# A change to a kernel

A Trainium2 kernel in raw Bass. Each change is traced through the code before it is run; then its result is given, and at the end why.

## The inputs

From the reference program:

~~~python
kernel_name = 'mk_cond_resid_d1_seqx_r2_c23976'
_drawn_inputs = setup_inputs
def setup_inputs(seed: int=0):
    np.random.seed(seed)
    _w = jnp.asarray
    def _rec_inputs():
        import jax
        import jax.numpy as jnp
        _rk = jax.random.key(seed)
        x = -0.0003929 + 0.9999 * jax.random.normal(jax.random.fold_in(_rk, 1), (8, 512, 512), jnp.float32)
        _lenS = 512 - jax.random.randint(jax.random.fold_in(_rk, 7), (8,), 0, max(1, 512 // 4) + 1, jnp.int32)
        _lenS2 = 512 - jax.random.randint(jax.random.fold_in(_rk, 8), (8,), 0, max(1, 512 // 4) + 1, jnp.int32)
        itok_B_0_2 = jax.random.randint(jax.random.fold_in(_rk, 11), (8,), 0, 3, jnp.int32)
        return (x, itok_B_0_2)
    x, itok_B_0_2 = _rec_inputs()
    def _L0_cond_setup():
        import jax, jax.numpy as jnp
        import numpy as np
        D_MODEL = 512
        D_FF = 2048
        N_EXPERTS = 5
        BATCH = 8
        SEQ = 1024
        def _gated_ffn(x, wi0, wi1, wo):
            g = jax.nn.gelu(x @ wi0, approximate=True)
            l = x @ wi1
            return g * l @ wo
        key = jax.random.key(seed)
        ks = jax.random.split(key, 12)
        s = 0.02
        inp = {'hidden_states': jax.random.normal(ks[0], (BATCH, SEQ, D_MODEL), jnp.float32), 'type_label': jax.random.randint(ks[1], (BATCH,), 0, N_EXPERTS, jnp.int32), 'Wi0': jax.random.normal(ks[2], (N_EXPERTS, D_MODEL, D_FF), jnp.float32) * s, 'Wi1': jax.random.normal(ks[3], (N_EXPERTS, D_MODEL, D_FF), jnp.float32) * s, 'Wo': jax.random.normal(ks[4], (N_EXPERTS, D_FF, D_MODEL), jnp.float32) * s, 'sWi0': jax.random.normal(ks[5], (D_MODEL, D_FF), jnp.float32) * s, 'sWi1': jax.random.normal(ks[6], (D_MODEL, D_FF), jnp.float32) * s, 'sWo': jax.random.normal(ks[7], (D_FF, D_MODEL), jnp.float32) * s, 'g0': jax.random.normal(ks[8], (2 * D_MODEL, D_MODEL), jnp.float32) * s, 'g1': jax.random.normal(ks[9], (D_MODEL, 2), jnp.float32) * s}
        return inp
    _L0_cond_all = _L0_cond_setup()
    _L0_cond_in = {k: v for k, v in _L0_cond_all.items() if k in ('Wi0', 'Wi1', 'Wo', 'sWi0', 'sWi1', 'sWo', 'g0', 'g1')}
    del _L0_cond_all
    return {'x': x, 'itok_B_0_2': itok_B_0_2, 'L0_cond_Wi0': _L0_cond_in['Wi0'], 'L0_cond_Wi1': _L0_cond_in['Wi1'], 'L0_cond_Wo': _L0_cond_in['Wo'], 'L0_cond_sWi0': _L0_cond_in['sWi0'], 'L0_cond_sWi1': _L0_cond_in['sWi1'], 'L0_cond_sWo': _L0_cond_in['sWo'], 'L0_cond_g0': _L0_cond_in['g0'], 'L0_cond_g1': _L0_cond_in['g1']}
def setup_inputs(seed=0):
    import zlib
    import numpy as np
    out = dict(_drawn_inputs(seed))
    spreads = {}
    factors = {'L0_cond_g0': 8.0, 'L0_cond_g1': 8.0}
    for name, (base, spread) in spreads.items():
        noise = np.random.default_rng([zlib.crc32(name.encode()), seed]).standard_normal(out[name].shape)
        drawn = base * np.exp(spread * noise) if base else spread * noise
        out[name] = jnp.asarray(drawn.astype(out[name].dtype))
    for name, factor in factors.items():
        out[name] = (out[name] * factor).astype(out[name].dtype)
    return out
~~~

## The kernel

This version passes the check below. Parts that the changes do not touch are left out, as marked.

~~~python
from contextlib import ExitStack
import concourse.bass as bass
from concourse import mybir
F32 = mybir.dt.float32
F32R = mybir.dt.float32r
I32 = mybir.dt.int32
ALU = mybir.AluOpType
ACT = mybir.ActivationFunctionType
AX = mybir.AxisListType
RADD = bass.bass_isa.ReduceOp.add
P = 128
HALF = 256
IDLE_MATMULS = 20
HI, LO = 0, 1
EXPERT, SHARED = 0, 1
GATE, LIN = 0, 1
P5, P1, P6, P2, P7, P3, P4 = range(7)
PRODUCTS = 7
# ... lines 19 to 21 left out
STEPS = 8
PAIR_STEPS = 3 * STEPS
PAIR_TURNS = 4 * STEPS
# ... lines 25 to 43 left out
def gelus(t):
    pair, q = divmod(t, PAIR_TURNS)
    wide = min(max(q - WIDE0, 0), 2 * STEPS)
    return 3 * (pair * PAIR_STEPS + q - wide + (wide + 1) // 2)
def products(t):
    pair, q = divmod(t, PAIR_TURNS)
    wide = min(max(q - WIDE0, 0), 2 * STEPS)
    return 3 * (pair * PAIR_STEPS + q - wide + wide // 2)
def a_splits(m, g):
    return 5 if m == 0 else m * 3 + (g + 4)
def x_splits(b, g):
    return 8 if b == 0 else b * 3 + (g + 6)
def build(nc, x_cols, x_rows, labels, experts, shared, g0_rows, g1_rows, out):
    BATCH, _, KC, TOK = x_cols.shape
    N_EXPERTS, CHUNKS, _, CHUNK_W = experts.shape
    D = KC * P
    MC = TOK // P
    WI = 2 * D
    NC = g0_rows.shape[1]
    PAIRS = BATCH // 2
    N_STEPS = PAIRS * PAIR_STEPS
    N_TURNS = PAIRS * PAIR_TURNS
    PAIR_ADDS = 2 * STEPS * MC
    assert CHUNK_W == WI + D and KC == 4 and MC == 4 and TOK == 2 * HALF and CHUNKS == 2 * STEPS and BATCH % 2 == 0
    with ExitStack() as ctx:
        def sb(name, shape, dt=F32):
            return ctx.enter_context(nc.sbuf_tensor(name, shape, dt))
        def sem(name):
            return ctx.enter_context(nc.semaphore(name))
        a_src = [sb(f"a_src{s}", [P, PRODUCTS, 2, 2, P]) for s in range(2)]
        a_op = [sb(f"a{p}", [P, PRODUCTS, 2, 2, P], F32R) for p in "hl"]
        raw_wo = sb("raw_wo", [P, 2, D])
        wo = [[sb(f"wo{s}{p}", [P, 2, D], F32R) for p in "hl"] for s in range(2)]
# ... lines 77 to 80 left out
        p5 = sb("p5", [P, 2, HALF])
        hs = [sb(f"hid{p}", [P, 2, 2, TOK], F32R) for p in "hl"]
        s_out = sb("s_out", [P, 2, MC, D])
        g0_sb = sb("g0_sb", [P, NC, D])
        g1_sb = sb("g1_sb", [P, 2, NC])
        gate_row = sb("gate_row", [P, 2, D])
        gate_sum = sb("gate_sum", [P, 2, NC])
        logit_prod = sb("logit_prod", [P, 2, NC])
# ... lines 89 to 95 left out
        gate_w = sb("gate_w", [P, 2])
        idle = sb("idle", [P, D], mybir.dt.bfloat16)
        labels_sb = sb("labels_sb", [1, BATCH], I32)
        x_res = g0_sb
        gate_prod = lin[:, 0, :, :].rearrange("p f t -> p (f t)")
# ... lines 101 to 107 stand in the diff
        ps_pv = ctx.enter_context(nc.psum_tensor("ps_pv", [P, 2, 512], F32))
        ps_p5, ps_v = ps_pv[:, 0, :], ps_pv[:, 1, :]
        ps_c11 = bank("ps_c11")
        ps_c21 = bank("ps_c21")
        ps_outs = ctx.enter_context(nc.psum_tensor("ps_outs", [P, MC, 512], F32))
        ps_out = [ps_outs[:, m, :] for m in range(MC)]
        def halves(ps):
            return ps.rearrange("p (a t) -> p a t", a=2)
        w_loaded = [sem(f"w_loaded{s}") for s in range(2)]
        wo_loaded = sem("wo_loaded")
        first_a = {i: sem(f"first_a{i}") for i in (P7, P2, P4)}
        first_a11 = [sem(f"first_a11_{a}") for a in (GATE, LIN)]
        first_b = {i: sem(f"first_b{i}") for i in (P1, P7, P2, P3)}
        x_loaded = sem("x_loaded")
        labels_loaded = sem("labels_loaded")
        gate_weights_loaded = sem("gate_weights_loaded")
        x_res_loaded = sem("x_res_loaded")
        last_rows_loaded = sem("last_rows_loaded")
# ... lines 126 to 130 left out
        a_ready = sem("a_ready")
        x_hi_done = sem("x_hi_done")
        x_ready = sem("x_ready")
        wo_hi_done = sem("wo_hi_done")
        wo_ready = sem("wo_ready")
        direct_done = sem("direct_done")
        p_done = [sem(f"p_done{i}") for i in range(PRODUCTS)]
        p1_copied = sem("p1_copied")
        p5_saved = sem("p5_saved")
        v_copied = sem("v_copied")
# ... lines 141 to 143 left out
        gelu_done = sem("gelu_done")
        product_done = sem("product_done")
        hid_hi_done = sem("hid_hi_done")
        hid_ready = sem("hid_ready")
# ... lines 148 to 150 left out
        row_spread = sem("row_spread")
        gate_prod_done = sem("gate_prod_done")
# ... lines 153 to 171 left out
        A_PLACE = {(0, 0): P1, (0, 1): P2, (1, 0): P7, (1, 1): P4}
        B_PLACE = {(0, 0): P1, (0, 1): P7, (1, 0): P2, (1, 1): P3}
        @block.sync
        def _(sp):
            label = {}
            def read_label(b):
                label[b] = sp.value_load(labels_sb[0:1, bass.ds(b, 1)], min_val=0, max_val=N_EXPERTS - 1)
            def chunk(n, i):
                pair, q = divmod(n, PAIR_STEPS)
                c = 2 * (q % STEPS) + i
                if is_wide(n):
                    return shared[c]
                return experts[bass.ds(label[2 * pair + (1 if q >= STEPS else 0)], 1), c].rearrange("e p w -> (e p) w")
            def load_a(n, i, j, done):
                sp.dma_start(a_src[n % 2][:, A_PLACE[i, j], :, :, :],
                             chunk(n, i)[:, 0:WI].rearrange("p (a k f) -> p a k f", a=2, k=KC)
# ... lines 188 to 194 stand in the diff
            def load_gate(net):
                sp.dma_start(g0_sb[:, :, :], g0_rows[:, :, net, :]).then_inc(gate_weights_loaded, 16)
            def load_rows(b):
                sp.dma_start(x_res[:, :, :], x_rows[bass.ds(b, 1)].rearrange("b p m d -> (b p) m d")
                             ).then_inc(x_res_loaded, 16)
            def load_last_rows():
                sp.wait_ge(x_ready, x_splits(BATCH - 1, 2))
                for to, (m0, m1) in zip(last_rows, LAST_ROWS):
                    sp.dma_start(to, x_rows[BATCH - 1][:, m0:m1, :]).then_inc(last_rows_loaded, 16)
            def store(b):
                sp.dma_start(out[bass.ds(b, 1)].rearrange("b p m d -> (b p) m d"), s_out[:, b % 2, :, :]
                             ).then_inc(out_stored, 16)
            def first_loads():
                sp.dma_start(labels_sb[:, :], labels).then_inc(labels_loaded, 16)
                load_b(x_cols[0], 0, 0, first_b[B_PLACE[0, 0]])
                load_b(x_cols[0], 1, 0, first_b[B_PLACE[1, 0]])
                sp.wait_ge(labels_loaded, 16)
# ... lines 212 to 223 left out
                load_wo(0)
# ... lines 225 to 228 left out
            def next_a(n):
                if n + 2 < N_STEPS:
                    done = w_loaded[n % 2]
                    sp.wait_ge(a_ready, a_splits(n, 0))
                    load_a(n + 2, 0, 0, done)
                    load_a(n + 2, 0, 1, done)
                    sp.wait_ge(a_ready, a_splits(n, 1))
                    load_a(n + 2, 1, 0, done)
# ... lines 237 to 243 stand in the diff
                last = b == BATCH - 1
                if b == 0:
                    first_loads()
                elif b % 2 == 1 and not last:
                    read_label(b + 1)
                for c in range(STEPS):
                    next_a(n0 + c)
                    if c == 1 and b > 0:
                        sp.wait_ge(gate_prod_done, (b - 1) * 2 * NC + NC)
                        load_gate(EXPERT)
# ... lines 254 to 259 stand in the diff
                    if c == 3 and b == 0:
                        sp.dma_start(g1_sb[:, :, :], g1_rows).then_inc(gate_weights_loaded, 16)
                        load_gate(SHARED)
                    if c == 5:
                        if b == 0:
                            sp.wait_ge(x_ready, x_splits(0, 2))
                        else:
                            sp.wait_ge(mixed, b * 2)
                        if not last:
                            next_x(b + 1)
                        if b > 0:
                            store(b - 1)
# ... lines 272 to 278 stand in the diff
                for c in range(STEPS):
                    next_a(n0 + c)
                    next_wo(n0 + c)
            schedule(expert_pass, shared_pass)
            for m in range(MC):
                sp.wait_ge(last_mixed, m + 1)
                sp.dma_start(out[BATCH - 1, :, m, :], s_out[:, 1, m, :]).then_inc(out_stored, 16)
            sp.wait_ge(out_stored, 16 * (BATCH - 1 + MC))
        @block.tensor
        def _(pe):
            def product(i, j, h, ps, start):
                for a in (GATE, LIN):
                    for k in range(2):
                        for q, (ap, xp) in enumerate(PASSES):
                            mm = nc.tensor.matmul(ps[:, a * HALF:(a + 1) * HALF], a_op[ap][:, i, a, k, :],
                                                  x_op[xp][:, j, k, h, :],
                                                  start=(start and a == 0 and k == 0 and q == 0),
                                                  stop=(a == 1 and k == 1 and q == 2), skip_group_check=True)
                return mm
# ... lines 298 to 313 left out
            def direct(i, j, ps, start, order, columns=(GATE, LIN)):
                for q, (ap, xp, ready) in enumerate(order):
                    for done, count in ready:
                        pe.wait_ge(done, count)
# ... lines 318 to 324 left out
            def first_step():
# ... lines 326 to 328 left out
                direct(P2, P2, ps_c11, False, [(HI, HI, [(a_hi_done, 3), (x_hi_done, 2)]), (HI, LO, [(x_ready, 2)]),
                                               (LO, HI, [(a_ready, 3)])]).then_inc(direct_done, 1)
# ... lines 331 to 337 left out
                product(P4, P3, 0, ps_out[1], False).then_inc(direct_done, 1)
            def c11_taken(t):
                if is_gate(t):
                    pe.wait_ge(gelu_done, gelus(t) + 1)
                else:
                    pe.wait_ge(product_done, products(t) + 1)
            def expert_tile(m, b, n):
                c = n % STEPS
                start = c == 0
                if c == 0 and b == BATCH - 1:
                    pe.wait_ge(negative_copied, m + 1)
                    start = False
                elif c == 0 and b % 2 == 1:
                    pe.wait_ge(added, (b // 2 + 1) * PAIR_ADDS - MC + (m + 1))
                elif c == 0 and b > 0:
                    pe.wait_ge(out_copied, (b - 1) * MC + (m + 1))
                down(m, n % 2, start, c == STEPS - 1, hidden_of[0]).then_inc(down_done, 1)
# ... lines 355 to 361 left out
            def expert_step(n, c, b):
                t = first_turn(n)
                h = b % 2
                def operands(i):
                    if i in (P1, P7, P4):
                        pe.wait_ge(a_ready, 6 if n == 1 and i == P1 else a_splits(n, (P1, P7, P4).index(i)))
                    if n == 1 and i == P6:
                        pe.wait_ge(a_ready, a_splits(1, 0))
                    if n > 1 and c == 0 and i == P1:
                        pe.wait_ge(x_ready, x_splits(b, 2))
                    if n == 1 and i in (P5, P6, P7, P4):
                        pe.wait_ge(x_ready, {P5: 5, P6: 6, P7: 7, P4: 8}[i])
                operands(P1)
                c11_taken(t - 1)
                product(P1, P1, h, ps_c11, True).then_inc(p_done[P1], 1)
                operands(P5)
                if n > 1:
                    pe.wait_ge(c12_done, t - 1)
                product(P5, P5, h, ps_p5, True).then_inc(p_done[P5], 1)
# ... lines 381 to 388 stand in the diff
                product(P7, P7, h, ps_v, False).then_inc(p_done[P7], 1)
                product(P3, P3, h, ps_p5, False).then_inc(p_done[P3], 1)
                pe.wait_ge(hid_ready, n)
                pe.wait_ge(wo_ready, n)
# ... lines 393 to 396 left out
                else:
                    if n == 1:
                        pe.wait_ge(product_done, 2)
                    of = b - 1 if c == 0 else b
                    for m in range(MC):
                        expert_tile(m, of, n - 1)
                operands(P4)
                pe.wait_ge(u_copied, t)
                product(P4, P4, h, ps_c21, False).then_inc(p_done[P4], 1)
            def shared_turn(n, c, b, a):
                t = first_turn(n) + a
                if a == GATE:
                    pe.wait_ge(a_ready, a_splits(n, 0))
# ... lines 410 to 412 left out
                wide_product(P1, a, ps_c11[:, :], True).then_inc(p_done[P1], 1)
                pe.wait_ge(c12_done, t - 1)
                wide_product(P5, a, ps_p5, True).then_inc(p_done[P5], 1)
                pe.wait_ge(p1_copied, t)
                wide_product(P6, a, ps_v, False).then_inc(p_done[P6], 1)
                wide_product(P2, a, ps_c11[:, :], False).then_inc(p_done[P2], 1)
                if a == GATE:
                    pe.wait_ge(a_ready, a_splits(n, 1))
                pe.wait_ge(v_copied, t)
                wide_product(P7, a, ps_v, False).then_inc(p_done[P7], 1)
                wide_product(P3, a, ps_p5, False).then_inc(p_done[P3], 1)
                if a == (GATE if c > 0 else LIN):
                    pe.wait_ge(hid_ready, n)
                    pe.wait_ge(wo_ready, n)
                for m in range(MC):
                    if c > 0:
                        shared_tile(m, a, b, n - 1)
                    elif a == LIN:
                        expert_tile(m, b, n - 1)
                if a == GATE:
                    pe.wait_ge(a_ready, a_splits(n, 2))
# ... lines 434 to 440 stand in the diff
                    shared_turn(n0 + c, c, b, GATE)
                    shared_turn(n0 + c, c, b, LIN)
            pe.wait_ge(idle_ready, 1)
            for i in range(IDLE_MATMULS):
                nc.tensor.matmul(ps_v, idle[:, 0:P], idle[:, :], start=True, stop=True)
# ... lines 446 to 463 stand in the diff
            for m in range(2, MC):
                expert_tile(m, b, n - 1)
            pe.wait_ge(hid_ready, N_STEPS + 2)
            for m in range(2, MC):
                down(m, 1, False, True, last_hs).then_inc(last_down_done, 1)
        @block.scalar
        def _(sc):
            def a_hi(m, g):
                if m == 1:
                    sc.wait_ge(direct_done, 4)
                else:
                    sc.wait_ge(p_done[LAST_OF[g]], last_turn(m - 1))
                sc.wait_ge(sums_done, m * 3 - (1 if g == 0 else 0))
                i, j = GROUPS[g]
                nc.scalar.copy(a_op[HI][:, i:j, :, :, :], a_src[m % 2][:, i:j, :, :, :]).then_inc(a_hi_done, 1)
            def x_hi(b, g, t):
                if t > 0:
                    sc.wait_ge(p_done[P4], t)
                sc.wait_ge(x_sums_done, b * 4 + (3 if g == 0 else 4))
                i, j = GROUPS[g]
                nc.scalar.copy(x_op[HI][:, i:j, :, b % 2, :], x_src[:, i:j, :, :]).then_inc(x_hi_done, 1)
            def first_a_hi(i):
                sc.wait_ge(first_a[i], 16)
                nc.scalar.copy(a_op[HI][:, i, :, :, :], a_src[0][:, i, :, :, :]).then_inc(a_hi_done, 1)
            def second_a_hi(i):
                sc.wait_ge(direct_done, 2)
                sc.wait_ge(sums_done, i // 2 + 1)
                nc.scalar.copy(a_op[HI][:, i:i + 2, :, :, :], a_src[1][:, i:i + 2, :, :, :]).then_inc(a_hi_done, 1)
            def first_x_hi(i):
                if i in first_b:
                    sc.wait_ge(first_b[i], 16)
                nc.scalar.copy(x_op[HI][:, i, :, 0, :], x_src[:, i, :, :]).then_inc(x_hi_done, 1)
            def wo_hi(n):
# ... lines 497 to 503 stand in the diff
                    sc.wait_ge(down_done, downs(down_turn(n - 1)))
                if is_wide(n):
                    nc.scalar.copy(hs[HI][:, :, :, :], act[:, :, :, :]).then_inc(hid_hi_done, 1)
                else:
# ... lines 508 to 514 stand in the diff
            def c21_gelu(t):
                if is_lin(t):
                    return
                if t > 0:
                    sc.wait_ge(p_done[P4], t)
                if is_gate(t):
                    gelu(act[:, :, 1, 0:HALF], halves(ps_c21[:, :]))
                else:
                    gelu(act[:, GATE, 1, 0:HALF], ps_c21[:, 0:HALF])
            def c21_taken(t):
                if is_gate(t):
                    sc.wait_ge(gelu_done, gelus(t) + 3)
                else:
                    sc.wait_ge(product_done, products(t) + 3)
# ... lines 529 to 545 stand in the diff
            def negative(m):
                sc.wait_ge(added, PAIRS * PAIR_ADDS - MC + (m + 1))
                nc.scalar.activation(ps_out[m], s_out[:, 1, m, :], ACT.Copy, scale=-1.0).then_inc(negative_copied, 1)
            def copies_out(b, t):
                sc.wait_ge(x_ready, x_splits(b + 1, 2))
                for m in range(MC):
                    copy_out(m, b, t)
            def first_step():
                sc.wait_ge(idle_ready, 1)
                nc.scalar.activation(exp_warm[:, :], idle[:, 0:1], ACT.Gelu_apprx_tanh)
                for i in (P1, P2):
                    first_x_hi(i)
                for a in (GATE, LIN):
                    sc.wait_ge(first_a11[a], 16)
                    nc.scalar.copy(a_op[HI][:, P1, a, :, :], a_src[0][:, P1, a, :, :]).then_inc(a_hi_done, 1)
# ... lines 561 to 567 left out
                for i, done in ((P5, 1), (P6, 2)):
                    sc.wait_ge(x_sums_done, done)
# ... lines 570 to 575 left out
            def copy_p1(t):
                sc.wait_ge(p_done[P1], t)
                if t > 1:
                    sc.wait_ge(c22_done, t - 1)
                    sc.wait_ge(c12_done, t - 1)
                nc.scalar.copy(ps_v, ps_c11[:, :]).then_inc(p1_copied, 1)
            def save_p5(t):
                sc.wait_ge(p_done[P5], t)
                nc.scalar.copy(p5[:, :, :], halves(ps_p5)).then_inc(p5_saved, 1)
            def copy_v(t):
                sc.wait_ge(p_done[P6], t)
                sc.wait_ge(p5_saved, t)
                nc.scalar.copy(ps_p5, ps_v).then_inc(v_copied, 1)
            def copy_u(t):
                sc.wait_ge(p_done[P7], t)
                c21_taken(t - 1)
# ... lines 592 to 603 stand in the diff
                    sc.wait_ge(x_sums_done, 4)
                    nc.scalar.copy(x_op[HI][:, P7, :, 0, :], x_src[:, P7, :, :]).then_inc(x_hi_done, 1)
                    save_p5(t)
                else:
                    hid_hi(n - 1)
                    save_p5(t)
                copy_v(t)
                if n == 1:
                    hid_hi(0)
# ... lines 613 to 621 stand in the diff
                if new_x and c == STEPS - 1:
                    x_hi(b + 1, 1, t0)
                    x_hi(b + 1, 2, t0)
                sc.wait_ge(p_done[P2], t)
                if is_wide(n - 1):
                    sc.wait_ge(hid_ready, n)
                gelu(act[:, GATE, 0, 0:HALF], ps_c11[:, 0:HALF])
                copy_u(t)
                a_hi(n + 1, 0)
                sc.wait_ge(c22_done, t)
                sc.wait_ge(c12_done, t)
                gelu(act[:, GATE, :, HALF:TOK], act[:, GATE, :, HALF:TOK])
                if new_x and c == STEPS - 2:
# ... lines 635 to 641 left out
            def shared_gate(n, c, b):
# ... lines 643 to 649 left out
                sc.wait_ge(p_done[P2], t)
                sc.wait_ge(hid_ready, n)
# ... lines 652 to 685 left out
        def _(dve):
            def lo(to, of, hi, done):
                nc.vector.tensor_tensor(to, of, hi.bitcast(F32), ALU.subtract).then_inc(done, 1)
            def weight_sums(m, i):
# ... lines 690 to 694 left out
                if i == 0:
                    dve.wait_ge(w_loaded[s], (m + 1) // 2 * 64)
                    nc.vector.tensor_tensor(at(P5), at(P7), at(P4), ALU.add).then_inc(sums_done, 1)
# ... lines 698 to 701 left out
                else:
                    dve.wait_ge(sums_done, m * 3 - 1)
                    nc.vector.tensor_tensor(at(P3), at(P2), at(P6), ALU.subtract).then_inc(sums_done, 1)
            def a_lo(m, g):
                dve.wait_ge(a_hi_done, a_splits(m, g))
                i, j = GROUPS[g]
                lo(a_op[LO][:, i:j, :, :, :], a_src[m % 2][:, i:j, :, :, :], a_op[HI][:, i:j, :, :, :], a_ready)
            def x_lo(b, g):
# ... lines 710 to 712 left out
                lo(x_op[LO][:, i:j, :, h, :], x_src[:, i:j, :, :], x_op[HI][:, i:j, :, h, :], x_ready)
            def first_a_lo(i, count):
                dve.wait_ge(a_hi_done, count)
                lo(a_op[LO][:, i, :, :, :], a_src[0][:, i, :, :, :], a_op[HI][:, i, :, :, :], a_ready)
            def second_a_lo(i, count):
                dve.wait_ge(a_hi_done, count)
                lo(a_op[LO][:, i:i + 2, :, :, :], a_src[1][:, i:i + 2, :, :, :], a_op[HI][:, i:i + 2, :, :, :],
                   a_ready)
            def first_x_lo(i, count):
                dve.wait_ge(x_hi_done, count)
                lo(x_op[LO][:, i, :, 0, :], x_src[:, i, :, :], x_op[HI][:, i, :, 0, :], x_ready)
            def difference(i, one, other):
                nc.vector.tensor_tensor(x_src[:, i, :, :], x_src[:, one, :, :], x_src[:, other, :, :], ALU.subtract
# ... lines 726 to 732 stand in the diff
                    lo(hs[LO][:, :, :, :], act[:, :, :, :], hs[HI][:, :, :, :], hid_ready)
                else:
                    lo(hs[LO][:, 0, :, :], act[:, LIN, :, :], hs[HI][:, 0, :, :], hid_ready)
            def last_hid_lo(t0, t1, count):
                dve.wait_ge(hid_hi_done, count)
                lo(last_hs[LO][:, :, t0:t1], act[:, LIN, :, t0:t1], last_hs[HI][:, :, t0:t1], hid_ready)
            def c11_product(t):
                if is_lin(t):
                    dve.wait_ge(gelu_done, gelus(t - 1) + 1)
                    dve.wait_ge(p_done[P2], t)
                    nc.vector.tensor_tensor(act[:, :, 0, 0:HALF], act[:, :, 0, 0:HALF], halves(ps_c11[:, :]), ALU.mult
                                            ).then_inc(product_done, 1)
                else:
                    dve.wait_ge(gelu_done, gelus(t) + 1)
                    nc.vector.tensor_tensor(act[:, LIN, 0, 0:HALF], act[:, GATE, 0, 0:HALF], ps_c11[:, HALF:2 * HALF],
                                            ALU.mult).then_inc(product_done, 1)
            def c21_product(t):
                if is_gate(t):
                    return
                if is_lin(t):
                    dve.wait_ge(gelu_done, gelus(t))
                    dve.wait_ge(p_done[P4], t)
                    nc.vector.tensor_tensor(act[:, :, 1, 0:HALF], act[:, :, 1, 0:HALF], halves(ps_c21[:, :]), ALU.mult
                                            ).then_inc(product_done, 1)
                else:
                    dve.wait_ge(gelu_done, gelus(t) + 3)
                    nc.vector.tensor_tensor(act[:, LIN, 1, 0:HALF], act[:, GATE, 1, 0:HALF], ps_c21[:, HALF:2 * HALF],
                                            ALU.mult).then_inc(product_done, 1)
            def rows_and_shared():
                dve.wait_ge(last_rows_loaded, 32)
                dve.wait_ge(added, PAIRS * PAIR_ADDS)
                for rows, (m0, m1) in zip(last_rows, LAST_ROWS):
                    nc.vector.tensor_tensor(rows, rows, s_out[:, 1, m0:m1, :], ALU.add).then_inc(rows_added, 1)
            def last_row():
                dve.wait_ge(last_down_done, 1)
                nc.vector.tensor_tensor(e_out[0:1, 0, :], ps_outs[0:1, 0, :], s_out[0:1, 1, 0, :], ALU.add
                                        ).then_inc(out_copied, 1)
            def c22(t, to):
                dve.wait_ge(u_copied, t)
                dve.wait_ge(p5_saved, t)
                nc.vector.tensor_tensor(to, halves(ps_v), p5[:, :, :], ALU.add).then_inc(c22_done, 1)
            def c12(t, to):
                dve.wait_ge(p_done[P3], t)
                nc.vector.tensor_tensor(to, halves(ps_p5), p5[:, :, :], ALU.add).then_inc(c12_done, 1)
            def add_tile(m, h, b, n, t, skip):
# ... lines 778 to 783 left out
                else:
                    dve.wait_ge(added, b // 2 * PAIR_ADDS + (n % STEPS * 2 + h - 2) * MC + (m + 1))
                    nc.vector.tensor_tensor(to, to, ps_out[m], ALU.add).then_inc(added, 1)
            def first_step():
# ... lines 788 to 801 left out
                first_x_lo(P5, 5)
                first_x_lo(P6, 6)
                dve.wait_ge(x_sums_done, 2)
                difference(P4, P2, P6)
                weight_sums(1, 0)
                weight_sums(1, 1)
                second_a_lo(P5, 6)
                second_a_lo(P6, 7)
                dve.wait_ge(gelu_done, 2)
                nc.vector.tensor_tensor(act[:, LIN, :, HALF:TOK], act[:, GATE, :, HALF:TOK], ps_outs[:, 0:2, HALF:2 * HALF],
                                        ALU.mult).then_inc(product_done, 1)
                weight_sums(1, 2)
                difference(P7, P3, P7)
            def last_step(n):
# ... lines 816 to 844 stand in the diff
                    return
                t = first_turn(n)
                new_x = b < BATCH - 1
                after_shared = b % 2 == 1 and c == 0
# ... lines 849 to 863 left out
                dve.wait_ge(hid_ready, n)
# ... lines 865 to 873 left out
                dve.wait_ge(gelu_done, gelus(t) + 2)
                nc.vector.tensor_tensor(act[:, LIN, :, HALF:TOK], act[:, LIN, :, HALF:TOK], act[:, GATE, :, HALF:TOK],
                                        ALU.mult).then_inc(product_done, 1)
                if new_x and c == STEPS - 2:
# ... lines 878 to 883 left out
            def between(b, c):
                if b > 0:
                    if c == 1:
                        gate_half(b - 1, 0)
                    if c == 2:
                        gate_half(b - 1, 1)
# ... lines 890 to 895 stand in the diff
                    if c == 5:
                        combine_expert(b - 1)
                if c == STEPS - 2 and b == BATCH - 1:
                    gate_half(b, 0)
                if c == STEPS - 1 and b < BATCH - 1:
                    x_lo(b + 1, 1)
                    x_lo(b + 1, 2)
            def shared_gate(n, c, b):
# ... lines 904 to 910 left out
                dve.wait_ge(hid_ready, n)
# ... lines 912 to 917 left out
            def shared_lin(n, c, b):
                t = last_turn(n)
                c11_product(t)
                dve.wait_ge(product_done, products(t) + 1)
# ... lines 922 to 925 left out
                dve.wait_ge(gelu_done, gelus(t - 1) + 2)
                nc.vector.tensor_tensor(act[:, :, :, HALF:TOK], act[:, :, :, HALF:TOK], lin[:, :, :, :], ALU.mult
                                        ).then_inc(product_done, 1)
                a_lo(n + 1, 0)
                if c > 0:
                    for m in range(MC):
                        add_tile(m, 1, b, n - 1, t, 0)
                a_lo(n + 1, 1)
            def gate_half(b, i):
# ... lines 935 to 945 stand in the diff
                    nc.vector.scalar_tensor_tensor(logit_prod[:, c, :], gate_sum[:, 1, :], 0.0, g1_sb[:, c, :],
                                                   ALU.max, ALU.mult, accum_out=logit_part[:, c:c + 1]
                                                   ).then_inc(logits_part_done, 1)
            def shift_logits(b):
                dve.wait_ge(logits_done, b + 1)
                nc.vector.tensor_reduce(minus_max[:, :], logits[:, :], AX.X, ALU.max, negate=True).then_inc(max_done, 1)
            def gate_weights(b):
# ... lines 953 to 955 left out
                nc.vector.tensor_scalar(gate_w[:, :], gate_exp[:, :], gate_inv[:, 0:1], None, ALU.mult
# ... lines 957 to 964 left out
            def combine_expert(b):
                dve.wait_ge(mixed, b * 2 + 1)
                dve.wait_ge(out_copied, (b + 1) * MC)
                nc.vector.scalar_tensor_tensor(s_out[:, b % 2, :, :], e_out[:, :, :], gate_w[:, EXPERT:EXPERT + 1],
                                               s_out[:, b % 2, :, :], ALU.mult, ALU.add).then_inc(mixed, 1)
            def expert_pass(b, n0):
                for c in range(1 if b == 0 else 0, STEPS):
                    expert_step(n0 + c, c, b)
            def shared_pass(b, n0):
                for c in range(STEPS):
                    shared_gate(n0 + c, c, b)
                    shared_lin(n0 + c, c, b)
            nc.vector.memset(idle[:, :], 0.0).then_inc(idle_ready, 1)
# ... lines 978 to 987 stand in the diff
            dve.wait_ge(rows_added, 2)
            tiles = [last_rows[0][:, m, :] for m in range(PRODUCTS - MC)] + [last_rows[1][:, 0, :]]
            for m in range(MC):
                dve.wait_ge(last_down_done, m + 1)
                nc.vector.scalar_tensor_tensor(s_out[:, 1, m, :], ps_out[m], gate_w[:, EXPERT:EXPERT + 1], tiles[m],
                                               ALU.mult, ALU.add).then_inc(last_mixed, 1)
        @block.gpsimd
        def _(pool):
# ... lines 996 to 998 left out
            def moving_sums(b):
                pool.wait_ge(x_loaded, b * 64)
                difference(P5, P7, P1)
# ... lines 1002 to 1006 left out
            def spread_shared(b):
                pool.wait_ge(added, (b // 2 + 1) * PAIR_ADDS - 2 * MC + b % 2 * MC + 1)
                nc.gpsimd.partition_broadcast(gate_row[:, 0, :], s_out[0:1, b % 2, 0, :]).then_inc(row_spread, 1)
            def spread_expert(b):
                pool.wait_ge(out_copied, b * MC + 1)
                nc.gpsimd.partition_broadcast(gate_row[:, 1, :], e_out[0:1, 0, :]).then_inc(row_spread, 1)
# ... lines 1013 to 1025 left out
def kernel(x, itok_B_0_2, L0_cond_Wi0, L0_cond_Wi1, L0_cond_Wo, L0_cond_sWi0, L0_cond_sWi1, L0_cond_sWo,
# ... lines 1027 to 1032 left out
    BATCH, TOK, D = x.shape
    E, _, F = L0_cond_Wi0.shape
    KC, MC, CHUNKS, NC = D // P, TOK // P, F // P, D // P
# ... lines 1036 to 1058 left out
~~~

## The check

Each version is built for the chip and then run in the instruction-level simulator with its race detector on. The run must end, and the outputs must be finite and agree with the reference within bounds. A version can fail by a data race, a semaphore race, a deadlock, NaN or inf, wrong values, a read of memory that it has not written, or a refusal by the build. The simulator fills memory that was never written with NaN and refuses most reads of bytes that still belong to an earlier tile.

## Change 1, to the kernel above

~~~diff
--- before.py
+++ after.py
@@ -101,7 +101,10 @@
         last_rows = [x_src[:, MC:PRODUCTS, :, :].rearrange("p m k t -> p m (k t)"),
                      lin[:, 1:2, :, :].rearrange("p m f t -> p m (f t)")]
         LAST_ROWS = [(0, PRODUCTS - MC), (PRODUCTS - MC, MC)]
-        last_hs = [t[:, 0:2, :, :, :].rearrange("p f a k t -> p f (a k t)") for t in a_op]
+        last_hs = [t[:, P6:P2 + 1, :, :, :].rearrange("p f a k t -> p f (a k t)") for t in a_op]
+        last_wo = a_src[0][:, P5:P1 + 1, :, :, :].rearrange("p f a k t -> p f (a k t)")
+        def wo_source(n):
+            return last_wo if n == PAIRS * PAIR_STEPS - 1 else raw_wo
         e_out = x_src[:, 0:MC, :, :].rearrange("p m k t -> p m (k t)")
         def bank(name):
             return ctx.enter_context(nc.psum_tensor(name, [P, 512], F32))
@@ -188,7 +191,7 @@
                              [:, :, 2 * j:2 * j + 2, :]).then_inc(done, 16)
             def load_wo(n):
                 for f in range(2):
-                    sp.dma_start(raw_wo[:, f, :], chunk(n, f)[:, WI:CHUNK_W]).then_inc(wo_loaded, 16)
+                    sp.dma_start(wo_source(n)[:, f, :], chunk(n, f)[:, WI:CHUNK_W]).then_inc(wo_loaded, 16)
             def load_b(cols, j, k, done):
                 sp.dma_start(x_src[:, B_PLACE[j, k], :, :], cols[:, 2 * j:2 * j + 2, k * HALF:(k + 1) * HALF]
                              ).then_inc(done, 16)
@@ -237,7 +240,10 @@
                     sp.wait_ge(a_ready, a_splits(n, 2))
                     load_a(n + 2, 1, 1, done)
             def next_wo(n):
-                if n + 1 < N_STEPS:
+                if n + 1 == N_STEPS - 1:
+                    sp.wait_ge(a_ready, a_splits(n, 2))
+                    load_wo(n + 1)
+                elif n + 1 < N_STEPS:
                     sp.wait_ge(wo_ready, n + 1)
                     load_wo(n + 1)
             def expert_pass(b, n0):
@@ -254,6 +260,8 @@
                     if c == 2 and b > 0:
                         sp.wait_ge(gate_prod_done, b * 2 * NC)
                         load_rows(b - 1)
+                        if last:
+                            load_last_rows()
                     if c == 4 and b > 0:
                         sp.wait_ge(mixed, b * 2 - 1)
                         load_gate(SHARED)
@@ -272,7 +280,6 @@
                     if c == 6 and last:
                         sp.wait_ge(gate_prod_done, b * 2 * NC + NC)
                         load_gate(EXPERT)
-                        load_last_rows()
                     next_wo(n0 + c)
             def shared_pass(b, n0):
                 read_label(b + 1)
@@ -381,8 +388,6 @@
                 operands(P6)
                 pe.wait_ge(p1_copied, t)
                 product(P6, P6, h, ps_v, False).then_inc(p_done[P6], 1)
-                if n == N_STEPS - 1:
-                    return
                 product(P2, P2, h, ps_c11, False).then_inc(p_done[P2], 1)
                 operands(P7)
                 pe.wait_ge(v_copied, t)
@@ -434,7 +439,7 @@
                 pe.wait_ge(u_copied, t)
                 wide_product(P4, a, ps_c21[:, :], False).then_inc(p_done[P4], 1)
             def expert_pass(b, n0):
-                for c in range(1 if b == 0 else 0, STEPS):
+                for c in range(1 if b == 0 else 0, STEPS - (1 if b == BATCH - 1 else 0)):
                     expert_step(n0 + c, c, b)
             def shared_pass(b, n0):
                 for c in range(STEPS):
@@ -446,18 +451,26 @@
             first_step()
             schedule(expert_pass, shared_pass)
             n, t, b = N_STEPS - 1, N_TURNS - 1, BATCH - 1
+            pe.wait_ge(a_ready, a_splits(n, 0))
+            c11_taken(t - 1)
+            product(P1, P1, 1, ps_c11, True).then_inc(p_done[P1], 1)
             pe.wait_ge(a_ready, a_splits(n, 2))
             pe.wait_ge(product_done, products(t))
             product(P4, P4, 1, ps_c21, True).then_inc(p_done[P4], 1)
+            pe.wait_ge(p1_copied, t)
+            product(P6, P6, 1, ps_v, False).then_inc(p_done[P6], 1)
+            product(P2, P2, 1, ps_c11, False).then_inc(p_done[P2], 1)
+            pe.wait_ge(a_ready, a_splits(n, 1))
             pe.wait_ge(v_copied, t)
             product(P7, P7, 1, ps_v, False).then_inc(p_done[P7], 1)
-            product(P2, P2, 1, ps_c11, False).then_inc(p_done[P2], 1)
-            product(P3, P3, 1, ps_p5, False).then_inc(p_done[P3], 1)
+            pe.wait_ge(product_done, products(t) + 1)
+            product(P5, P5, 1, ps_c11, True).then_inc(p_done[P5], 1)
             pe.wait_ge(hid_ready, n)
+            expert_tile(0, b, n - 1)
             pe.wait_ge(wo_ready, N_STEPS)
-            expert_tile(0, b, n - 1)
             pe.wait_ge(hid_ready, N_STEPS)
             down(0, 1, False, True, last_hs).then_inc(last_down_done, 1)
+            product(P3, P3, 1, ps_p5, False).then_inc(p_done[P3], 1)
             expert_tile(1, b, n - 1)
             pe.wait_ge(hid_ready, N_STEPS + 1)
             down(1, 1, False, True, last_hs).then_inc(last_down_done, 1)
@@ -497,7 +510,7 @@
                 sc.wait_ge(wo_loaded, n * 32 + 32)
                 if n > 1:
                     sc.wait_ge(down_done, downs(down_turn(n - 2)))
-                nc.scalar.copy(wo[n % 2][HI][:, :, :], raw_wo[:, :, :]).then_inc(wo_hi_done, 1)
+                nc.scalar.copy(wo[n % 2][HI][:, :, :], wo_source(n)[:, :, :]).then_inc(wo_hi_done, 1)
             def hid_hi(n):
                 sc.wait_ge(product_done, products(last_turn(n) + 1))
                 if n > 0:
@@ -508,7 +521,7 @@
                     nc.scalar.copy(hs[HI][:, 0, :, :], act[:, LIN, :, :]).then_inc(hid_hi_done, 1)
             def last_hid_hi(t0, t1):
                 sc.wait_ge(product_done, products(N_TURNS) - (1 if t1 <= HALF else 0))
-                sc.wait_ge(p_done[P5], N_TURNS - 1)
+                sc.wait_ge(p_done[P2], N_TURNS - 1)
                 nc.scalar.copy(last_hs[HI][:, :, t0:t1], act[:, LIN, :, t0:t1]).then_inc(hid_hi_done, 1)
             def gelu(to, of):
                 nc.scalar.activation(to, of, ACT.Gelu_apprx_tanh).then_inc(gelu_done, 1)
@@ -529,17 +542,25 @@
             def copy_out(m, b, t):
                 sc.wait_ge(down_done, downs(t) - MC + (m + 1))
                 nc.scalar.copy(e_out[:, m, :], ps_out[m]).then_inc(out_copied, 1)
-            def last_gelus(n, t):
+            def last_step(n, t):
+                c21_gelu(t - 1)
+                a_hi(n, 2)
+                copy_p1(t)
+                hid_hi(n - 1)
                 wo_hi(n)
+                sc.wait_ge(p_done[P6], t)
+                nc.scalar.copy(ps_p5, ps_v).then_inc(v_copied, 1)
                 sc.wait_ge(p_done[P4], t)
                 sc.wait_ge(hid_ready, n)
                 nc.scalar.copy(act[:, :, 1, 0:HALF], halves(ps_c21[:, :])).then_inc(p4_copied, 1)
+                sc.wait_ge(p_done[P2], t)
+                gelu(act[:, GATE, 0, 0:HALF], ps_c11[:, 0:HALF])
                 sc.wait_ge(c21_summed, 1)
                 gelu(act[:, GATE, 1, 0:HALF], act[:, GATE, 1, 0:HALF])
-                sc.wait_ge(p_done[P2], t)
-                gelu(act[:, GATE, 0, 0:HALF], ps_c11[:, 0:HALF])
                 last_hid_hi(0, P)
                 last_hid_hi(P, HALF)
+                sc.wait_ge(p_done[P5], t)
+                nc.scalar.copy(p5[:, :, :], halves(ps_c11[:, :])).then_inc(p5_saved, 1)
                 sc.wait_ge(c22_done, t)
                 sc.wait_ge(c12_done, t)
                 gelu(act[:, GATE, :, HALF:TOK], act[:, GATE, :, HALF:TOK])
@@ -592,12 +613,12 @@
                 nc.scalar.copy(ps_c21[:, :], ps_v).then_inc(u_copied, 1)
             def expert_step(n, c, b):
                 t = first_turn(n)
-                very_last = n == N_STEPS - 1
+                if n == N_STEPS - 1:
+                    last_step(n, t)
+                    return
                 new_x = b < BATCH - 1
                 t0 = t - c - 1
                 c21_gelu(t - 1)
-                if very_last:
-                    a_hi(n, 2)
                 copy_p1(t)
                 if n == 1:
                     a_hi(1, 1)
@@ -613,9 +634,6 @@
                 if b == BATCH - 1 and c == 1:
                     for m in range(MC):
                         negative(m)
-                if very_last:
-                    last_gelus(n, t)
-                    return
                 a_hi(n, 2)
                 if n == 1:
                     first_x_hi(P4)
@@ -726,7 +744,7 @@
                                         ).then_inc(x_sums_done, 1)
             def wo_lo(n):
                 dve.wait_ge(wo_hi_done, n + 1)
-                lo(wo[n % 2][LO][:, :, :], raw_wo[:, :, :], wo[n % 2][HI][:, :, :], wo_ready)
+                lo(wo[n % 2][LO][:, :, :], wo_source(n)[:, :, :], wo[n % 2][HI][:, :, :], wo_ready)
             def hid_lo(n):
                 dve.wait_ge(hid_hi_done, n + 1)
                 if is_wide(n):
@@ -816,29 +834,27 @@
                 t = N_TURNS - 1
                 c21_product(t - 1)
                 a_lo(n, 2)
-                rows_and_shared()
                 hid_lo(n - 1)
                 wo_lo(n)
+                dve.wait_ge(hid_ready, n)
+                dve.wait_ge(gelu_done, gelus(t) + 1)
+                nc.vector.tensor_tensor(act[:, LIN, 0, 0:HALF], act[:, GATE, 0, 0:HALF], ps_c11[:, HALF:2 * HALF], ALU.mult
+                                        ).then_inc(product_done, 1)
                 dve.wait_ge(p4_copied, 1)
                 dve.wait_ge(p_done[P7], t)
                 for a in (GATE, LIN):
                     to = act[:, a, 1, 0:HALF]
                     nc.vector.tensor_tensor(to, to, ps_v[:, a * HALF:(a + 1) * HALF], ALU.add).then_inc(c21_summed, 1)
                 dve.wait_ge(c21_summed, 2)
-                dve.wait_ge(gelu_done, gelus(t) + 1)
+                dve.wait_ge(gelu_done, gelus(t) + 2)
                 to = act[:, LIN, 1, 0:HALF]
                 nc.vector.tensor_tensor(to, to, act[:, GATE, 1, 0:HALF], ALU.mult).then_inc(product_done, 1)
+                last_hid_lo(0, P, N_STEPS)
+                last_hid_lo(P, HALF, N_STEPS + 1)
                 dve.wait_ge(p5_saved, t)
                 nc.vector.tensor_tensor(act[:, :, 1, HALF:TOK], halves(ps_v), p5[:, :, :], ALU.add).then_inc(c22_done, 1)
-                dve.wait_ge(gelu_done, gelus(t) + 2)
-                nc.vector.tensor_tensor(act[:, LIN, 0, 0:HALF], act[:, GATE, 0, 0:HALF], ps_c11[:, HALF:2 * HALF], ALU.mult
-                                        ).then_inc(product_done, 1)
-                last_hid_lo(0, P, N_STEPS)
+                last_row()
                 c12(t, act[:, :, 0, HALF:TOK])
-                last_hid_lo(P, HALF, N_STEPS + 1)
-                dve.wait_ge(gelu_done, gelus(t) + 3)
-                nc.vector.tensor_tensor(act[:, LIN, :, HALF:TOK], act[:, LIN, :, HALF:TOK], act[:, GATE, :, HALF:TOK],
-                                        ALU.mult).then_inc(product_done, 1)
             def expert_step(n, c, b):
                 if n == N_STEPS - 1:
                     last_step(n)
@@ -890,6 +906,8 @@
                         gate_logits(b - 1)
                     if c == 3:
                         shift_logits(b - 1)
+                        if b == BATCH - 1:
+                            rows_and_shared()
                     if c == 4:
                         gate_weights(b - 1)
                         combine_shared(b - 1)
@@ -935,11 +953,13 @@
                 dve.wait_ge(gate_weights_loaded, (b * 2 + i + 2) * 16)
                 dve.wait_ge(row_spread, b * 2 + (i + 1))
                 for c in range(NC):
-                    if i or c:
-                        dve.wait_ge(gate_prod_done, b * (2 * NC) + (i * NC + c))
-                    nc.vector.tensor_tensor_reduce(gate_prod, g0_sb[:, c, :], gate_row[:, i, :],
-                                                   1.0, gate_sum[:, 0, c:c + 1] if i else 0.0, ALU.mult, ALU.add,
-                                                   gate_sum[:, i, c:c + 1]).then_inc(gate_prod_done, 1)
+                    gate_sum_of(b, i, c)
+            def gate_sum_of(b, i, c):
+                if i or c:
+                    dve.wait_ge(gate_prod_done, b * (2 * NC) + (i * NC + c))
+                nc.vector.tensor_tensor_reduce(gate_prod, g0_sb[:, c, :], gate_row[:, i, :],
+                                               1.0, gate_sum[:, 0, c:c + 1] if i else 0.0, ALU.mult, ALU.add,
+                                               gate_sum[:, i, c:c + 1]).then_inc(gate_prod_done, 1)
             def gate_logits(b):
                 dve.wait_ge(gate_prod_done, b * (2 * NC) + 2 * NC)
                 for c in range(2):
@@ -978,10 +998,16 @@
             first_step()
             schedule(expert_pass, shared_pass)
             last = BATCH - 1
-            last_row()
+            dve.wait_ge(gate_weights_loaded, last * 32 + 48)
+            dve.wait_ge(row_spread, BATCH * 2)
+            gate_sum_of(last, 1, 0)
+            dve.wait_ge(gelu_done, gelus(N_TURNS - 1) + 3)
+            nc.vector.tensor_tensor(act[:, LIN, :, HALF:TOK], act[:, LIN, :, HALF:TOK], act[:, GATE, :, HALF:TOK], ALU.mult
+                                    ).then_inc(product_done, 1)
+            for c in range(1, NC):
+                gate_sum_of(last, 1, c)
+            gate_logits(last)
             last_hid_lo(HALF, TOK, N_STEPS + 2)
-            gate_half(last, 1)
-            gate_logits(last)
             shift_logits(last)
             gate_weights(last)
             dve.wait_ge(weight_step, BATCH * 2)
~~~

### Trace

1. The hunks, in order.
 - `last_hs` moves from slots 0:2 of `a_op` to P6:P2+1 (slots 2, 3). `last_wo` is new (slots 0, 1 of `a_src[0]`), and so is `wo_source`.
 - `load_wo` writes `wo_source(n)`. `next_wo` for n+1 = N_STEPS-1 waits on `a_ready` instead of `wo_ready`.
 - `load_last_rows` moves from c == 6 to c == 2 of the last pass.
 - PE: the last step leaves the loop; the tail issues P1, P4, P6, P2, P7, P5 (into `ps_c11`), tile 0, down 0, P3.
 - ACT: `last_step` replaces `last_gelus`. `wo_hi` reads `wo_source`. `last_hid_hi` waits on P2.
 - DVE: `wo_lo` reads `wo_source`. `last_step` is reordered, `rows_and_shared` moves to c == 3, and the gate tail is split by `gate_sum_of`.

2. Numbers: BATCH 8, PAIRS 4, PAIR_STEPS 24, so N_STEPS = 96; N_TURNS = 128; last n = 95, t = 127. `a_splits(94,2)` = 282 + 6 = 288; `a_splits(95, g)` = 289, 290, 291.

3. Shape of `last_wo`: slots P5 = 0 to P1 = 1, each 2·2·128 = 512 F32, gives [P, 2, 512], the same as `raw_wo`. `last_hs` has the same shape in F32R. All legal for DMA, ACT and DVE in SBUF.

4. Are the bytes of `a_src[0]` free when load 95 lands? Step 94 uses `a_src[0]`, and no step 96 load exists because `n + 2 < N_STEPS` fails. SP waits for 288, posted by `a_lo(94, 2)`, the last split of step 94. Its `a_hi` copies precede it through `a_hi_done`, and its sums through `sums_done`. The data side closes.

5. Does `wo_loaded` still separate two loads? Each `load_wo` posts 2 × 16. `wo_hi(n)` does `sc.wait_ge(wo_loaded, n * 32 + 32)`, so `wo_hi(94)` waits for 3040. Before, load 95 waited for `wo_ready` 95, posted by `wo_lo(94)`, which follows `wo_hi(94)`; that wait was therefore already over. Now load 95 waits only for `a_ready` 288.

6. Does 288 imply that `wo_hi(94)` has passed its wait? `last_step` calls `wo_hi(95)` and not `wo_hi(94)`, so step 94 or earlier holds the latter. In ACT's `expert_step` the lines up to `a_hi(n, 2)`, and on through `a_hi(n + 1, 0)` and the HALF:TOK gelu, are all printed, and none is a `wo_hi`. It therefore sits in the omitted end of the step (635 to 641), after `a_hi(94, 2)`. Its exact line is not shown. A place one step earlier would make the explicit `wo_hi(n)` in `last_step` redundant.

7. The chain: ACT `a_hi(94, 2)` posts `a_hi_done`; DVE `a_lo(94, 2)` posts `a_ready` 288; SP issues load 95. Nothing there needs load 94 to have landed. Load 94 was issued by `next_wo(93)` on `wo_ready` 94, which concerns load 93. Between the two, `next_a(94)` issues nothing.

8. So load 94 and load 95 can be in flight together on one semaphore. Before them the count is 94·32 = 3008. The wait for 3040 can be met by 32 increments drawn from four DMAs. Does SP queue order save it? The Trainium skill's DMA page says completion is not FIFO per issuing engine, and that two DMAs in flight sharing one semaphore can let a wait pass before the earlier data has landed. It asks for one semaphore per in-flight slot. The first loads here do use one semaphore each (`first_a`, `first_b`). The suspicion stands: `wo_hi(94)` may be released by increments of load 95.

9. PE tail: tile 0 for step 94 now precedes `wo_ready` N_STEPS. It needs `wo_lo(94)`. `hid_ready` 95 comes from `hid_lo(94)`, issued on DVE in `last_step` after all of step 94, which includes `wo_lo(94)`. The skill's PSUM page calls the VectorE queue strict FIFO. That gives the order. Down 0 with wo[1] stays behind `wo_ready` 96.

10. `last_hs` slots P6 and P2: the last readers are products P6 and P2 of step 95. `last_hid_hi` waits `p_done[P2]` 127, and P6 precedes P2 on PE, where matmuls complete in program order. Slots P5, P1 and P7 are untouched, so the later P5 and P7 read intact operands.

11. `ps_c11` reuse: P5 with start waits `product_done` products(127)+1. That is the DVE product reading columns 256 to 511, itself behind the gelu reading 0 to 255 (`gelus(t) + 1`). `ps_p5` receives V by the ACT copy after `p_done[P6]`, and `copy_p1` has waited for `c12_done` 126. P3 accumulates on bits left set by earlier matmuls. C22 = `ps_v` + `p5` and C12 = `ps_p5` + `p5` keep their terms.

12. Gelu order is now c11, c21, HALF:TOK, and products follow it. `last_hid_hi(0, P)` needs products(128) - 1, which is both first-half products. DVE's waits of `gelus(t) + 1`, + 2 and + 3 match.

13. A cycle? DVE `last_row` waits for down 0, which needs `hid_ready` 96 from `last_hid_lo(0, P)`, issued earlier on DVE. Down 0 precedes P3 on PE, and `c12` comes after `last_row`. ACT's p5 copy needs P5, issued before tile 0. No cycle appears.

14. `last_rows` at c == 2: SP has waited for `gate_prod_done` 7·2·NC, posted on DVE after the shared pass's uses of `lin`. `gate_prod` is `lin[:, 0]` and the rows land in `lin[:, 1]` and slots 4 to 6 of `x_src`; `e_out` holds slots 0 to 3. `rows_and_shared` at c == 3 waits `last_rows_loaded` 32 and all of `added`. Its reads of `s_out[:, 1]` precede the final writes behind `rows_added`. This closes. The split gate waits, 7·32 + 48 = 272, equal the earlier (14 + 1 + 2)·16.

15. Weighing: the arithmetic, banks and order of the tail hold. The one open place is `wo_loaded`, whose wait for 3040 is no longer ordered before load 95's increments. In typical timing load 94 lands long before, so values would come out right, but the race detector judges ordering. The forecast is a semaphore race, with some doubt because the line holding `wo_hi(94)` is left out.

Verdict before the run: it fails with a semaphore race (chance of passing: 30 in 100).

### Result

The version failed with a semaphore race.

~~~text
SemaphoreRace: Activation (I-19127) waits for semaphore $102 wo_loaded >= 3040, which can be met by SP (I-2697) (incremented it to 3024), SP (I-2702) (incremented it to 3040) and also by SP (I-2710) (incremented it to 3056), SP (I-2715) (incremented it to 3072): on hardware the wait may pass after either.
~~~

## Trying a fix

Steps 7 and 8 found this. Load 94 supplies SP's increments to 3024 and 3040, load 95 those to 3056 and 3072; ACT's wait for 3040 can count either. SP must see `wo_loaded` at 3040 before issuing load 95; this keeps the early load and `last_wo`.

~~~diff
--- before.py
+++ after.py
@@ -242,4 +242,5 @@
             def next_wo(n):
                 if n + 1 == N_STEPS - 1:
+                    sp.wait_ge(wo_loaded, (n + 1) * 32)
                     sp.wait_ge(a_ready, a_splits(n, 2))
                     load_wo(n + 1)
~~~

At n = 94 the new wait is for 3040, the total of loads 0 to 94, so load 95's increments come after every increment that ACT's wait counts. Load 94 is already issued and needs nothing from load 95, so no cycle arises. The remaining risk is a fault hidden until now, chiefly tile 0 reading `wo[0]` behind `hid_ready` 95 without its own `wo_ready` wait. The queue order of DVE probably covers that. Chance of passing: 85 in 100.

The patched version passed the check.

The run confirms that SP's wait for 3040 before load 95 cures the race; the patched version was not run on a chip. It keeps the early issue and `last_wo`, but gives up having loads 94 and 95 in flight together. "SP must see `wo_loaded` at 3040" is too strong: a semaphore of its own for load 95, waited on in `wo_hi(95)`, is another place to mend.

## Why change 1 failed

The rule is on the Trainium skill's DMA page: two DMAs in flight that share a semaphore let a wait pass before the earlier data has landed. Before the change, `sp.wait_ge(wo_ready, n + 1)` ordered load 95 behind `wo_lo(94)`, and so behind the wait in `wo_hi(94)`.

A chip could give wrong values: the page reports stale reads from this pattern on trn2, and `wo_hi(94)` could copy a partly loaded `raw_wo`. How often is not measured.

The trace in hindsight. The forecast was right. Steps 5, 7 and 8 decided it. One sentence of step 5 is too strong: load 95 does not wait only for `a_ready` 288. SP also passes `sp.wait_ge(gate_prod_done, b * 2 * NC + NC)` at c == 6 of the last pass, before `next_wo(94)`, and the trace does not weigh that wait; the message shows that it does not close the race.

Step 6 rested on left-out lines for the place of `wo_hi(94)`; the message settles that its wait is not ordered against load 95's increments. Step 9 also leaned on the unprinted place of `wo_lo(94)`. The patched version keeps that tail order, the bank reuse of step 11 and the early row loads of step 14, so the simulator accepts them.

To carry over. When a DMA load is issued earlier by swapping the wait before it, check not only that its new destination is free but also that its increments come after the wait for the earlier load on the same semaphore, or after the increments which that wait counts; if neither holds, the count can be met by either load. A semaphore of its own for the later load also avoids this.
